# A change to a kernel

A Trainium2 kernel in raw Bass. Each change is traced through the code before it is run; then its result is given, and at the end why.

## The inputs

The reference program's inputs, by name, type and shape:

~~~text
x: float32 [16, 256, 512]
ctx_1024: float32 [16, 256, 512]
mask_Bx1x1xS2_if1: int32 [16, 1, 1, 256]
mask_BxS2_bk0: bool [16, 256]
L0_xattn_Wv: float32 [512, 512]
L0_xattn_bv: float32 [512]
L0_xattn_Wk: float32 [512, 512]
L0_xattn_bk: float32 [512]
L0_xattn_Wq: float32 [512, 512]
L0_xattn_bq: float32 [512]
L0_xattn_Wo: float32 [512, 512]
L0_xattn_bo: float32 [512]
L0_ffn_w_gate: float32 [2048, 512]
L0_ffn_w_up: float32 [2048, 512]
L0_ffn_w_down: float32 [512, 2048]
L1_xattn_ln_g: float32 [512]
L1_xattn_ln_b: float32 [512]
L1_xattn_Wq: float32 [512, 512]
L1_xattn_Wkv: float32 [512, 1024]
L1_xattn_Wo: float32 [512, 512]
L1_ffn_w_gate: float32 [8, 512]
L1_ffn_w1: float32 [8, 512, 256]
L1_ffn_w2: float32 [8, 256, 512]
L1_ffn_w3: float32 [8, 512, 256]
L1_ffn_sw1: float32 [512, 512]
L1_ffn_sw2: float32 [512, 512]
L1_ffn_sw3: float32 [512, 512]
L1_ffn_expert_bias: float32 [8]
~~~

## The kernel

This version passes the check below. Parts that the changes do not touch are left out, as marked.

~~~python
import concourse.bass as bass
from concourse import mybir
from contextlib import ExitStack
F32 = mybir.dt.float32
F32R = mybir.dt.float32r
BF16 = mybir.dt.bfloat16
U32 = mybir.dt.uint32
ALU = mybir.AluOpType
ACT = mybir.ActivationFunctionType
AX = mybir.AxisListType
P = 128
BATCH, SEQ, DIM = 16, 256, 512
# ... lines 13 to 30 left out
    def plus(self, k):
        return Element(self.index, self.par + k, self.count, self.group)
    def has(self, k):
        return not isinstance(self.n, int) or self.n + k < self.count
# ... lines 35 to 53 left out
def rows_of(t, el, tiles=QT):
# ... lines 55 to 70 left out
    def count(self, kinds, u, el):
        def upto(n):
            return sum(v[0] in kinds for v, _ in self.order[:self.place[u, n] + 1])
        if isinstance(el.n, int):
            return upto(el.n)
        each = sum(v[0] in kinds for v in self.iteration)
        return el.n * each + (upto(self.MIDDLE) - self.MIDDLE * each)
    def before_in_bank(self, u, el):
        n = el.n if isinstance(el.n, int) else self.MIDDLE
        for v, m in reversed(self.order[:self.place[u, n]]):
            if self.bank(v, Element(0, m, self.batches)) == self.bank(u, el):
                return v, el.plus(m - n)
        return None, None
def attention_phase(nc, tag, heads, x_in, ctx_in, mask_in, mask_value, x_out, w_views, q_bias, k_bias,
                    v_bias, out_bias, ln_gain, ln_bias, spent=(), batches=BATCH):
    hd = DIM // heads
    hpg = P // hd
    GROUPS = KC
    pairs = heads // 2
    QUADS = heads // 4
    S_SETS = 4 // hpg
    sm_scale = float(hd) ** -0.5
    normed_twice = ln_gain is not None
    with ExitStack() as ctx:
        def sb(name, shape, dt=F32):
            return ctx.enter_context(nc.sbuf_tensor(f"{tag}_{name}", shape, dt))
        sems = []
        def sem(name):
            sems.append(ctx.enter_context(nc.semaphore(f"{tag}_{name}")))
            return sems[-1]
        def bank(name):
            return ctx.enter_context(nc.psum_tensor(f"{tag}_{name}", [P, 512], F32))
        wq, wk, wv, wo = [sb(w, [P, 2, KC, DIM], F32R) for w in ("wq", "wk", "wv", "wo")]
        ident = sb("ident", [P, P])
        cols = sb("cols", [P, 6, KC])
        BQ, BK, BV, GAIN, LBIAS = range(5)
        bo_row = sb("bo_row", [P, DIM])
        neg_half = sb("neg_half", [P, QT])
        xbuf = sb("xbuf", [P, 2, QT, DIM])
        cbuf = sb("cbuf", [P, 2, QT, DIM])
        resb = sb("resb", [P, 2, QT, DIM])
        mraw = sb("mraw", [P, 2, SEQ], mask_in.dtype)
        mbias = sb("mbias", [P, 2, SEQ])
        xn = sb("xn", [P, QT, DIM])
        stats = sb("stats", [P, QT, 6])
        mv = sb("mv", [P, QT, 2])
        ln = sb("ln", [P, 6, QT])
        xnT = sb("xnT", [P, 2, KC, SEQ], F32R)
        cT = sb("cT", [P, 2, KC, SEQ], F32R)
        qT = sb("qT", [P, 2, 2, KC, SEQ], F32R)
        kT = sb("kT", [P, 2, 2, KC, SEQ], F32R)
        vb = sb("vb", [P, 2, QT, DIM])
        probs = sb("probs", [P, 4, 2, QT, SEQ])
        negm = sb("negm", [P, 4, 2, QT])
        ssum = sb("ssum", [P, 4, 2 * QT])
        rinv = sb("rinv", [P, 4, 2 * QT])
        pT = sb("pT", [P, 2, hpg, QT, SEQ])
        oT = sb("oT", [P, 2, 2, KC, SEQ], F32R)
        stage_q = probs[:, 2:4].rearrange("p s h t k -> p (s h t k)")
        stage_k = probs[:, 0:2].rearrange("p s h t k -> p (s h t k)")
        stage_v = vb[:].rearrange("p s t k -> p (s t k)")
        stage_o = pT[:].rearrange("p g h t k -> p (g h t k)")[:, 0:KC * DIM]
        view_q, view_k, view_v, view_o = w_views
        WEIGHTS = {"Wv": (0, view_v, stage_v, wv), "Wk": (1, view_k, stage_k, wk), "Wq": (2, view_q, stage_q, wq),
                   "Wo": (3, view_o, stage_o, wo)}
        s_bank = [bank(f"s{i}") for i in range(4)]
        x_bank = [bank("x0"), bank("x1")]
        pt_bank = bank("pt")
        o_bank = bank("o")
        w_loaded = [sem(f"w_loaded{i}") for i in range(4)]
        (cols_loaded, ident_zero, consts_ready, w_gained, w_hi, w_lo, qbias_mm, cols_ready,
         x_loaded0, x_loaded1, c_loaded0, c_loaded1, m_loaded0, m_loaded1, r_loaded0, r_loaded1,
         stored0, stored1, bn_done, stats_ready, ln_step, xn_ready, mbias_ready, res_ready,
         x_done, hi_done, lo_done, v_done, s_done, ttr_done, exp_done, recip_done, even_normed, odd_normed,
         pt_done, even_out, odd_out, pv_done, othi_done, otlo_done, out_done) = [sem(s) for s in (
             "cols_loaded ident_zero consts_ready w_gained w_hi w_lo qbias_mm cols_ready "
             "x_loaded0 x_loaded1 c_loaded0 c_loaded1 m_loaded0 m_loaded1 r_loaded0 r_loaded1 "
             "stored0 stored1 bn_done stats_ready ln_step xn_ready mbias_ready res_ready "
             "x_done hi_done lo_done v_done s_done ttr_done exp_done recip_done even_normed odd_normed "
             "pt_done even_out odd_out pv_done othi_done otlo_done out_done").split()]
# ... lines 151 to 157 stand in the diff
        else:
            SLOTS = [[["tc0", "tc1"], ["tx0", "tx1"], ["k0a", "k0b", "q0a", "q0b"], ["o0a", "o0b"]],
                     [["o1a", "o1b"], ["k1a", "k1b"], ["q1a", "q1b", "v0a"], ["v0b", "v1a", "v1b"]]]
        BEHIND = ("o0", "o1")
        def finished(parts):
            return [u.rstrip("b") for u in parts if u[-1] != "a"]
        UNITS = [u for quad in SLOTS for parts in quad for u in finished(parts)]
        ALL, SPLIT = "tvkqo", "tkq"
        PROLOGUE = ["Wv", "tc0", "tc1", "Wk", "v0", "v1", "tx0", "Wq", "tx1", "k0", "k1", "Wo", "q0", "q1"]
        PE_PROLOGUE = ["tc0", "tc1", "Wv", "v0", "v1", "tx0", "Wk", "tx1", "Wq", "k0", "k1", "q0", "q1", "Wo"]
        FIRST_UNITS = [u for u in PE_PROLOGUE if u not in WEIGHTS]
        units = UnitOrder(FIRST_UNITS, UNITS, BEHIND, batches)
        NCOLS = sum(b is not None for b in (q_bias, k_bias, v_bias, ln_gain, ln_bias, out_bias))
        def bank_of(el, u):
            return x_bank[units.bank(u, el)]
        def owner(el, u):
            return el.plus(units.offset(u))
        def exists(el, u):
            n = el.n
            return not isinstance(n, int) or 0 <= n + units.offset(u) < batches
        def has_before(el):
            return not isinstance(el.n, int) or el.n > 0
        def next_quad(el, q):
# ... lines 181 to 187 stand in the diff
            if back == 0:
                return el, 2 * q
            return (el, 2 * q - 1) if q > 0 else (el.plus(-1), GROUPS - 1)
        def feature_rows(u):
            bias = {"q": BQ, "k": BK}[u[0]]
            if (q_bias is None and not normed_twice) if u[0] == "q" else k_bias is None:
                bias = None
            return [2 * int(u[1]), 2 * int(u[1]) + 1], bias
        def slot_of(q, h):
            return 2 * (q % 2) + h // 2
        with nc.Block() as block:
            @block.sync
            def _(sp):
                def load_weight(name):
                    n, view, stage, _ = WEIGHTS[name]
                    sp.dma_start(stage.rearrange("p (k n) -> p k n", k=KC), view.rearrange("(k p) n -> p k n", p=P)) \
                      .then_inc(w_loaded[n], 16)
                def load_columns():
                    for n, b in enumerate((q_bias, k_bias, v_bias, ln_gain, ln_bias)):
                        if b is not None:
                            sp.dma_start(cols[:, n, :], b.rearrange("(k p) -> p k", p=P),
                                         allow_slow_non_contiguous=True).then_inc(cols_loaded, 16)
                    if out_bias is not None:
                        sp.dma_start(bo_row[:], out_bias.rearrange("(a n) -> a n", a=1).broadcast_to([P, DIM])) \
                          .then_inc(cols_loaded, 16)
                def load(el):
                    xs, cs = rows_of(x_in, el), rows_of(ctx_in, el)
                    ms = mask_in[bass.ds(el.n, 1), :].broadcast_to([P, SEQ])
                    wait_apart(sp, xn_ready, (el.n - 1) * QT)
                    sp.dma_start(xbuf[:, el.par], xs).then_inc(x_loaded[el.par], 16)
                    wait_apart(sp, x_done, units.count(ALL, "tc1", el.plus(-2)))
                    sp.dma_start(cbuf[:, el.par], cs).then_inc(c_loaded[el.par], 16)
                    wait_apart(sp, mbias_ready, el.n - 1)
                    sp.dma_start(mraw[:, el.par], ms).then_inc(m_loaded[el.par], 16)
                def load_first(dst, src, par, done):
                    sp.dma_start(dst[:, par], rows_of(src, Element(0, par, batches))).then_inc(done[par], 16)
                def store(el):
                    dst = rows_of(x_out, el)
                    wait_apart(sp, out_done, (el.n + 1) * QT)
                    sp.dma_start(dst, resb[:, el.par]).then_inc(stored[el.par], 16)
                load_first(cbuf, ctx_in, 0, c_loaded)
                load_weight("Wv")
                load_first(xbuf, x_in, 0, x_loaded)
                load_columns()
                load_weight("Wk")
                load_weight("Wq")
                load_first(xbuf, x_in, 1, x_loaded)
                load_first(cbuf, ctx_in, 1, c_loaded)
                for par in range(2):
                    sp.dma_start(mraw[:, par], mask_in[par:par + 1, :].broadcast_to([P, SEQ])).then_inc(m_loaded[par], 16)
                load_weight("Wo")
                load_first(resb, x_in, 0, r_loaded)
                def iteration(el):
                    if el.has(2):
                        load(el.plus(2))
                    nxt, prev = el.plus(1), el.plus(-1)
                    if has_before(el):
                        store(prev)
                    if el.has(1):
                        rs = rows_of(x_in, nxt)
                        if has_before(el):
                            wait_apart(sp, stored[prev.par], prev.dma())
                        sp.dma_start(resb[:, nxt.par], rs).then_inc(r_loaded[nxt.par], 16)
                run_elements(sp, batches, iteration)
                store(Element(0, batches - 1, batches))
                for par in range(2):
                    sp.wait_ge(stored[par], batches // 2 * 16)
            @block.gpsimd
            def _(pool):
                clear_semaphores(nc, spent)
                nc.gpsimd.memset(ident[:], 0.0).then_inc(ident_zero, 1)
                nc.gpsimd.memset(neg_half[:], -0.5).then_inc(consts_ready, 1)
                pool.wait_ge(ident_zero, 1)
                nc.gpsimd.affine_select(out=ident[:], in_=ident[:], compare_op=ALU.not_equal, fill=1.0, base=0,
                                        pattern=[[-1, P]], channel_multiplier=1).then_inc(consts_ready, 1)
                pool.wait_ge(consts_ready, 2)
                LN_STEPS = 9 if normed_twice else 4
                def normalise(el):
                    step = [0]
                    def chained(ins):
# ... lines 268 to 305 left out
                def iteration(el):
                    for q in range(QUADS):
                        ne, nq = next_quad(el, q)
                        for m in range(2) if nq > 0 or el.has(1) else ():
                            norm_probs(ne, nq, m)
                        if q == QUADS // 2 - 1 and el.has(2):
                            normalise(el.plus(2))
                        if q == QUADS - 1 and out_bias is not None:
                            add_out_bias(el)
                run_elements(pool, batches, iteration)
            @block.scalar
            def _(act):
                def hi_of_weight(name):
                    n, _, stage, w = WEIGHTS[name]
                    act.wait_ge(w_loaded[n], 16)
                    if name == "Wq" and normed_twice:
                        act.wait_ge(w_gained, KC)
                    nc.scalar.activation(w[:, HI].rearrange("p k n -> p (k n)"), stage, ACT.Copy).then_inc(w_hi, 1)
                    if name == "Wq" and normed_twice:
                        act.wait_ge(qbias_mm, 1)
                        nc.scalar.activation(cols[:, BQ], o_bank[:, 0:KC], ACT.Copy).then_inc(cols_ready, 1)
                        act.wait_ge(cols_ready, 1)
                    if name == "Wq":
                        act.wait_ge(cols_loaded, NCOLS * 16)
                def hi_of(el, u):
                    if u[0] == "o":
                        return
                    act.wait_ge(x_done, units.count(ALL, u, el))
                    src = bank_of(el, u)
                    t = int(u[-1])
                    if u[0] == "v":
                        nc.scalar.activation(vb[:, el.par, t], src[:], ACT.Copy).then_inc(v_done, 1)
                    elif u[0] == "t":
                        dst = {"c": cT, "x": xnT}[u[1]]
                        nc.scalar.activation(dst[:, HI, :, t * P:(t + 1) * P],
                                             src[:].rearrange("p (k n) -> p k n", k=KC), ACT.Copy) \
                            .then_inc(hi_done, 1)
                    else:
                        dst = {"q": qT, "k": kT}[u[0]]
                        fs, bias = feature_rows(u)
                        if bias is None:
                            nc.scalar.activation(dst[:, el.par, HI, fs[0]:fs[0] + 2].rearrange("p f n -> p (f n)"),
                                                 src[:], ACT.Copy).then_inc(hi_done, 1)
                        else:
                            for m, f in enumerate(fs):
                                last = nc.scalar.activation(dst[:, el.par, HI, f], src[:, m * SEQ:(m + 1) * SEQ],
                                                            ACT.Identity, bias=cols[:, bias, f:f + 1])
                            last.then_inc(hi_done, 1)
                def hi_of_slot(el, q, j):
                    for u in finished(SLOTS[q][j]):
                        if exists(el, u):
                            hi_of(owner(el, u), u)
                def exps(el, q, h):
                    s = slot_of(q, h)
                    for t in range(QT):
                        act.wait_ge(ttr_done, (el.n * heads + 4 * q + h) * QT + t + 1)
                        pr = probs[:, s, h % 2, t]
                        nc.scalar.activation(pr, pr, ACT.Exp, bias=negm[:, s, h % 2, t:t + 1], scale=-1.0,
                                             accum_out=ssum[:, s, QT * (h % 2) + t:QT * (h % 2) + t + 1]) \
                            .then_inc(exp_done, 1)
                def probs_out(el, q, j):
                    h = 4 * q + j
                    act.wait_ge(pt_done, el.n * heads + h + 1)
                    nc.scalar.activation(pT[:, (h // hpg) % 2, h % hpg].rearrange("p t n -> p (t n)"),
                                         pt_bank[:], ACT.Copy).then_inc(odd_out, 1)
                def attn_hi(el, g):
                    act.wait_ge(pv_done, el.n * GROUPS + g + 1)
                    if v_bias is None:
                        nc.scalar.activation(oT[:, el.par, HI, g], o_bank[:, 0:SEQ], ACT.Copy).then_inc(othi_done, 1)
                    else:
                        nc.scalar.activation(oT[:, el.par, HI, g], o_bank[:, 0:SEQ], ACT.Identity,
                                             bias=cols[:, BV, g:g + 1]).then_inc(othi_done, 1)
                def attn_hi_after(el, q, j):
                    if j in PV_AFTER:
                        ge, g = group_of(el, q, PV_AFTER[j])
                        if ge is el or has_before(el):
                            attn_hi(ge, g)
                for u in PROLOGUE:
                    if u in WEIGHTS:
                        hi_of_weight(u)
                    else:
                        hi_of(Element(0, 0, batches), u)
                for h in range(4):
                    exps(Element(0, 0, batches), 0, h)
                def iteration(el):
                    for q in range(QUADS):
                        ne, nq = next_quad(el, q)
# ... lines 393 to 401 stand in the diff
                        if more:
                            exps(ne, nq, 2)
                        attn_hi_after(el, q, 2)
                        if more:
                            exps(ne, nq, 3)
                        hi_of_slot(el, q, 2)
                        probs_out(el, q, 3)
                        hi_of_slot(el, q, 3)
                run_elements(act, batches, iteration)
                attn_hi(Element(0, batches - 1, batches), GROUPS - 1)
            @block.vector
            def _(dve):
                def lo_of_weight(name):
                    n, _, stage, w = WEIGHTS[name]
                    if name == "Wq" and normed_twice:
                        dve.wait_ge(w_loaded[n], 16)
                        dve.wait_ge(cols_loaded, NCOLS * 16)
                        dve.wait_ge(qbias_mm, 1)
                        for k in range(KC):
                            rows = stage[:, k * DIM:(k + 1) * DIM]
                            nc.vector.tensor_scalar(rows, rows, cols[:, GAIN, k:k + 1], None, ALU.mult) \
                                .then_inc(w_gained, 1)
                        dve.wait_ge(w_gained, KC)
                    dve.wait_ge(w_hi, n + 1)
                    nc.vector.tensor_tensor(w[:, LO].rearrange("p k n -> p (k n)"), stage,
                                            w[:, HI].rearrange("p k n -> p (k n)").bitcast(F32), ALU.subtract) \
                        .then_inc(w_lo, 1)
                    if name == "Wq" and normed_twice:
                        dve.wait_ge(cols_ready, 1)
                    if name == "Wq":
                        dve.wait_ge(cols_loaded, NCOLS * 16)
                def row_stats(el):
                    dve.wait_ge(x_loaded[el.par], el.dma())
                    wait_for(dve, xn_ready, el.n * QT)
                    for t in range(QT):
                        nc.vector.bn_stats(stats[:, t], xbuf[:, el.par, t]).then_inc(bn_done, 1)
                    wait_apart(dve, bn_done, (el.n + 1) * QT)
                    for t in range(QT):
                        last = nc.vector.bn_aggr(mv[:, t], stats[:, t])
                    last.then_inc(stats_ready, 1)
                def mask_bias(el):
                    dve.wait_ge(m_loaded[el.par], el.dma())
                    nc.vector.tensor_scalar(mbias[:, el.par], mraw[:, el.par], 0.0, mask_value,
                                            ALU.is_equal, ALU.mult).then_inc(mbias_ready, 1)
                def scores_out(el, q, h):
                    s = slot_of(q, h)
                    wait_apart(dve, s_done, (el.n * QUADS + q) * S_SETS + h * S_SETS // 4 + 1)
                    for t in range(QT):
                        nc.vector.tensor_tensor_reduce(
                            out=probs[:, s, h % 2, t], in0=s_bank[h][:, t * SEQ:(t + 1) * SEQ],
                            in1=mbias[:, el.par], scale=-sm_scale, scalar=BIG, op0=ALU.add, op1=ALU.min,
                            accum_out=negm[:, s, h % 2, t:t + 1]).then_inc(ttr_done, 1)
                def probs_out(el, q, j):
                    h = 4 * q + j
                    dve.wait_ge(pt_done, el.n * heads + h + 1)
                    nc.vector.tensor_copy(pT[:, (h // hpg) % 2, h % hpg].rearrange("p t n -> p (t n)"), pt_bank[:]) \
                        .then_inc(even_out, 1)
                def recip(el, q, m):
                    s, pair = slot_of(q, 2 * m), el.n * pairs + 2 * q + m
                    dve.wait_ge(exp_done, (pair + 1) * 2 * QT)
                    nc.vector.reciprocal(rinv[:, s], ssum[:, s]).then_inc(recip_done, 1)
                    dve.wait_ge(recip_done, pair + 1)
                    for t in range(QT):
                        pr = probs[:, s, 0, t]
                        last = nc.vector.tensor_scalar(pr, pr, rinv[:, s, t:t + 1], None, ALU.mult)
                    last.then_inc(even_normed, 1)
                def rows_out(el, t):
                    if out_bias is None:
                        dve.wait_ge(r_loaded[el.par], el.dma())
                    else:
                        dve.wait_ge(res_ready, (el.n + 1) * QT)
                    dve.wait_ge(x_done, units.count(ALL, f"o{t}", el))
                    nc.vector.tensor_tensor(resb[:, el.par, t], bank_of(el, f"o{t}")[:], resb[:, el.par, t], ALU.add) \
                        .then_inc(out_done, 1)
                def lo_of(el, u):
                    if u[0] == "v":
                        return
                    t = int(u[-1])
                    if u[0] == "o":
                        rows_out(el, t)
                        return
                    dve.wait_ge(hi_done, units.count(SPLIT, u, el))
                    src = bank_of(el, u)
                    if u[0] == "t":
                        dst = {"c": cT, "x": xnT}[u[1]]
                        cut = slice(t * P, (t + 1) * P)
                        nc.vector.tensor_tensor(dst[:, LO, :, cut], src[:].rearrange("p (k n) -> p k n", k=KC),
                                                dst[:, HI, :, cut].bitcast(F32), ALU.subtract).then_inc(lo_done, 1)
                        return
                    dst = {"q": qT, "k": kT}[u[0]]
                    fs, bias = feature_rows(u)
                    if bias is None:
                        hi, lo = (dst[:, el.par, part, fs[0]:fs[0] + 2].rearrange("p f n -> p (f n)")
                                  for part in (HI, LO))
                        nc.vector.tensor_tensor(lo, src[:], hi.bitcast(F32), ALU.subtract).then_inc(lo_done, 1)
                    else:
                        for m, f in enumerate(fs):
                            last = nc.vector.scalar_tensor_tensor(
                                dst[:, el.par, LO, f], src[:, m * SEQ:(m + 1) * SEQ], cols[:, bias, f:f + 1],
                                dst[:, el.par, HI, f].bitcast(F32), ALU.add, ALU.subtract)
                        last.then_inc(lo_done, 1)
                def lo_of_slot(el, q, j):
                    for u in finished(SLOTS[q][j]):
                        if exists(el, u):
                            lo_of(owner(el, u), u)
                def attn_lo(el, g):
                    dve.wait_ge(othi_done, el.n * GROUPS + g + 1)
                    if v_bias is None:
                        nc.vector.tensor_tensor(oT[:, el.par, LO, g], o_bank[:, 0:SEQ], oT[:, el.par, HI, g].bitcast(F32),
                                                ALU.subtract).then_inc(otlo_done, 1)
                    else:
                        nc.vector.scalar_tensor_tensor(oT[:, el.par, LO, g], o_bank[:, 0:SEQ], cols[:, BV, g:g + 1],
                                                       oT[:, el.par, HI, g].bitcast(F32), ALU.add, ALU.subtract) \
                            .then_inc(otlo_done, 1)
                def attn_lo_after(el, q, j):
                    if j in PV_AFTER:
                        ge, g = group_of(el, q, PV_AFTER[j])
                        if ge is el or has_before(el):
                            attn_lo(ge, g)
                row_stats(Element(0, 0, batches))
                for u in PROLOGUE:
                    if u in WEIGHTS:
                        lo_of_weight(u)
                    else:
                        lo_of(Element(0, 0, batches), u)
                mask_bias(Element(0, 0, batches))
                row_stats(Element(0, 1, batches))
                for h in range(4):
                    scores_out(Element(0, 0, batches), 0, h)
                for m in range(2):
                    recip(Element(0, 0, batches), 0, m)
                def iteration(el):
                    for q in range(QUADS):
# ... lines 535 to 549 stand in the diff
                        attn_lo_after(el, q, 1)
                        if more:
                            scores_out(ne, nq, 3)
                        probs_out(el, q, 2)
                        lo_of_slot(el, q, 1)
                        attn_lo_after(el, q, 2)
                        if more:
                            recip(ne, nq, 0)
                        lo_of_slot(el, q, 2)
                        if more:
                            recip(ne, nq, 1)
                        if q == QUADS // 2 - 1 and el.has(2):
                            row_stats(el.plus(2))
                run_elements(dve, batches, iteration)
                last = Element(0, batches - 1, batches)
                lo_of_slot(last, QUADS - 1, 3)
                attn_lo(last, GROUPS - 1)
                for t in range(QT):
                    rows_out(last, t)
            @block.tensor
            def _(pe):
                pe.wait_ge(consts_ready, 2)
                def weight_ready(name):
                    n, _, stage, _ = WEIGHTS[name]
                    if name == "Wq" and normed_twice:
                        pe.wait_ge(w_loaded[n], 16)
                        pe.wait_ge(cols_loaded, NCOLS * 16)
                        for f in range(KC):
                            for k in range(KC):
                                last = nc.tensor.matmul(o_bank[:, f:f + 1], stage[:, k * DIM + f * P:k * DIM + (f + 1) * P],
                                                        cols[:, LBIAS, k:k + 1], start=(k == 0), stop=(k == KC - 1))
                        last.then_inc(qbias_mm, 1)
                        pe.wait_ge(cols_ready, 1)
                    pe.wait_ge(w_lo, n + 1)
                def bank_free(el, u):
                    v, ve = units.before_in_bank(u, el)
                    if v is None:
                        return
                    if v[0] == "v":
                        pe.wait_ge(v_done, units.count("v", v, ve))
                    elif v[0] == "o":
                        pe.wait_ge(out_done, units.count("o", v, ve))
                    else:
                        pe.wait_ge(lo_done, units.count(SPLIT, v, ve))
                def use(el, u):
                    part, u = (u[-1], u[:-1]) if u[-1] in "ab" else ("", u)
                    halves = {"a": range(KC // 2), "b": range(KC // 2, KC), "": range(KC)}[part]
                    if part != "b":
                        bank_free(el, u)
                    dst, t = bank_of(el, u), int(u[-1])
                    if u[0] == "t":
                        if u[1] == "x":
                            pe.wait_ge(xn_ready, el.n * QT + t + 1)
                            src = xn[:, t]
                        else:
                            pe.wait_ge(c_loaded[el.par], el.dma())
                            src = cbuf[:, el.par, t]
                        for k in range(KC):
                            last = nc.tensor.transpose(dst[:, k * P:(k + 1) * P], src[:, k * P:(k + 1) * P], ident[:])
                    elif u[0] in "vo":
                        if u[0] == "v":
                            pe.wait_ge(lo_done, units.count(SPLIT, f"tc{t}", el))
                        src, w = (cT, wv) if u[0] == "v" else (oT[:, el.par], wo)
                        for k in halves:
                            if u[0] == "o" and t == 0:
                                pe.wait_ge(otlo_done, el.n * GROUPS + k + 1)
                            for a, b in TERMS:
                                last = nc.tensor.matmul(dst[:], src[:, a, k, t * P:(t + 1) * P], w[:, b, k],
                                                        start=(k == 0 and (a, b) == TERMS[0]),
                                                        stop=(k == KC - 1 and (a, b) == TERMS[-1]))
                    else:
                        w, src, need = (wq, xnT, "tx1") if u[0] == "q" else (wk, cT, "tc1")
                        pe.wait_ge(lo_done, units.count(SPLIT, need, el))
                        for m, f in enumerate(feature_rows(u)[0]):
                            if part == "ab"[1 - m]:
                                continue
                            for k in range(KC):
                                for a, b in TERMS:
                                    last = nc.tensor.matmul(dst[:, m * SEQ:(m + 1) * SEQ],
                                                            w[:, b, k, f * P:(f + 1) * P], src[:, a, k],
                                                            start=(k == 0 and (a, b) == TERMS[0]),
                                                            stop=(k == KC - 1 and (a, b) == TERMS[-1]))
                    if part != "a":
                        last.then_inc(x_done, 1)
                def use_slot(el, q, j):
                    for u in SLOTS[q][j]:
                        name = u.rstrip("ab")
                        if exists(el, name):
                            use(owner(el, name), u)
                def scores(el, q):
                    pe.wait_ge(lo_done, units.count(SPLIT, quad_needs(q), el))
                    wait_for(pe, ttr_done, (el.n * QUADS + q) * 4 * QT)
# ... lines 642 to 682 left out
                def iteration(el):
                    for q in range(QUADS):
                        ne, nq = next_quad(el, q)
                        for j in range(4):
                            transpose_probs(el, q, j)
                            if j == 0 and (nq > 0 or el.has(1)):
                                scores(ne, nq)
                            if j in PV_AFTER:
                                ge, g = group_of(el, q, PV_AFTER[j])
# ... lines 692 to 708 left out
        def sb(name, shape, dt=F32):
# ... lines 710 to 1103 left out
        def sb(name, shape, dt=F32):
# ... lines 1105 to 1418 left out
                before = rsb("before", [P, EXPERTS, EXPERTS])
# ... lines 1420 to 1423 left out
                row = rsb("row", [P, tiles, 2])
# ... lines 1425 to 1682 left out
        return nc.dram_tensor(name, shape, F32, kind="Internal").ap()
# ... lines 1684 to 1710 left out
~~~

## The check

Each version is built for the chip and then run in the instruction-level simulator with its race detector on. The run must end, and the outputs must be finite and agree with the reference within bounds. A version can fail by a data race, a semaphore race, a deadlock, NaN or inf, wrong values, a read of memory that it has not written, or a refusal by the build. The simulator fills memory that was never written with NaN and refuses most reads of bytes that still belong to an earlier tile.

## Change 1, to the kernel above

~~~diff
--- before.py
+++ after.py
@@ -151,7 +151,7 @@
         x_loaded, c_loaded = (x_loaded0, x_loaded1), (c_loaded0, c_loaded1)
         m_loaded, r_loaded, stored = (m_loaded0, m_loaded1), (r_loaded0, r_loaded1), (stored0, stored1)
         if QUADS == 4:
-            SLOTS = [[["tc0"], [], ["o0a", "o0b"], ["tc1", "o1a"]],
+            SLOTS = [[["tc0"], ["o0a"], ["o0b", "tc1"], ["o1a"]],
                      [["o1b"], ["tx0", "v0a"], ["v0b", "tx1"], ["k0a"]],
                      [["k0b"], ["q0a"], ["q0b"], ["v1a"]],
                      [["v1b"], ["k1a", "k1b"], ["q1a"], ["q1b"]]]
@@ -181,7 +181,7 @@
             return (el, q + 1) if q + 1 < QUADS else (el.plus(1), 0)
         def quad_needs(q):
             return "q" + str(q // 2 if QUADS == 4 else q)
-        PV_AFTER = {1: -1} if QUADS == 4 else {1: -1, 2: 0}
+        PV_AFTER = {0: -1} if QUADS == 4 else {1: -1, 2: 0}
         def group_of(el, q, back):
             if hpg == 4:
                 return (el, q - 1) if q > 0 else (el.plus(-1), GROUPS - 1)
@@ -393,9 +393,10 @@
                         more = nq > 0 or el.has(1)
                         if more:
                             exps(ne, nq, 0)
+                        probs_out(el, q, 1)
+                        attn_hi_after(el, q, 0)
+                        attn_hi_after(el, q, 1)
                         hi_of_slot(el, q, 0)
-                        probs_out(el, q, 1)
-                        attn_hi_after(el, q, 1)
                         if more:
                             exps(ne, nq, 1)
                         hi_of_slot(el, q, 1)
@@ -535,15 +536,17 @@
                         ne, nq = next_quad(el, q)
                         more = nq > 0 or el.has(1)
                         probs_out(el, q, 0)
+                        if q == QUADS - 1 and el.has(1):
+                            mask_bias(el.plus(1))
+                        if more:
+                            scores_out(ne, nq, 0)
                         if q > 0:
                             lo_of_slot(el, q - 1, 3)
                         elif has_before(el):
                             lo_of_slot(el.plus(-1), QUADS - 1, 3)
-                        if q == 0 and el.has(1):
-                            mask_bias(el.plus(1))
                         if more:
-                            scores_out(ne, nq, 0)
                             scores_out(ne, nq, 1)
+                        attn_lo_after(el, q, 0)
                         lo_of_slot(el, q, 0)
                         if more:
                             scores_out(ne, nq, 2)
~~~

### Trace

1. Hunks in order.
   - `SLOTS` for `QUADS == 4`: `o0a` moves to slot (0,1); `o0b` joins `tc1` in (0,2); `o1a` stays in (0,3). Touches `x_bank`, `x_done`, `out_done`.
   - `PV_AFTER` for `QUADS == 4`: key 1 becomes 0. Touches `o_bank`, `pv_done`, `othi_done`, `otlo_done`.
   - Scalar queue: `probs_out(el, q, 1)` and the `attn_hi_after` calls go ahead of `hi_of_slot(el, q, 0)`.
   - Vector queue: `mask_bias(el.plus(1))` moves from q == 0 to q == QUADS - 1; `scores_out(ne, nq, 0)` goes directly behind it, ahead of the old slot 3; `attn_lo_after(el, q, 0)` is added.

2. Slot order. The finished list for the first quad was tc0, o0, tc1, o1 and is again tc0, o0, tc1, then o1 from (1,0). The order from which `units.count` and `before_in_bank` are formed is therefore unchanged. `o0` now finishes in slot 2 instead of slot 2 (`o0b` was already there), and `tc1` moves from 3 to 2. Scalar and vector queues both walk `finished(SLOTS[q][j])`, so `x_done`, `hi_done` and `lo_done` counts follow the same order.

3. Can `o0a` wait for ever? It runs on the tensor queue at q = 0, j = 1 and needs `otlo_done` for k = 0 and 1 of the previous element, groups finished earlier. `o0b` at j = 2 needs k = 3. That group is the `PV_AFTER` one at q = 0, j = 0; vector does `attn_lo_after(el, 0, 0)` ahead of `lo_of_slot(el, 0, 0)`, and scalar does `attn_hi` after `probs_out(…, 1)`. The latter needs the j = 1 transpose, which is issued before `o0b`. No printed line closes a cycle.

4. Does the early `scores_out(ne, nq, 0)` wait on something behind it? Its scores are issued at j = 0. At q = 1, nq = 2 needs `q1`, whose low half vector makes through slot (3,3) during q = 0. At q = 3, nq = 0 needs `q0`, finished in (2,2). For `QUADS == 2`, `q1` finishes in (1,2), and slot (1,3) holds only v units, for which `lo_of` returns. These close. The internal waits of the PV matmuls and transposes are in omitted lines.

5. `mraw` reuse: the load of element n waits `mbias_ready` n - 1, that is, masks 0 to n - 2 done. For n = 2 this is 1, and mask 0 is made in the prologue. For n = 3 it is 2: mask 1 is now made in iteration 0 at q = QUADS - 1, and the load is in iteration 1. Buffer and progress both hold.

6. `mbias` read after write. In iteration 0, q = 3: `ne, nq` = (element 1, 0). Vector issues `mask_bias(el.plus(1))`, writing `mbias[:, 1]` with `.then_inc(mbias_ready, 1)`. The next vector compute instruction is the `tensor_tensor_reduce` of `scores_out(ne, 0, 0)` with `in1=mbias[:, el.par]`, par 1: the same 256 columns. Does something between them wait for the write? The only wait is `wait_apart(dve, s_done, (1 * 4 + 0) * S_SETS + 1)`. With heads 16, hpg is 4 and `S_SETS` is 1, so the value is 5.

7. Could `s_done` = 5 imply that the mask is finished? `scores` waits `lo_done` for `q0` and `ttr_done` at 4 * 4 * 2 = 32. Both were incremented by vector instructions issued before the mask, so the tensor queue can raise `s_done` with the mask still in flight. No vector wait on `mbias_ready` exists in the printed vector code. The Trainium skill on the Vector engine states that the drain between ops does not make a same-engine read-after-write safe, and that a semaphore or one intervening DVE op removes the stale read. Neither is here.

8. Was the old place covered? The mask was written at q = 0 and read at q = QUADS - 1, with waits such as `recip_done`, incremented by later vector instructions, in between. In the prologue `mask_bias` is followed by `row_stats`, whose `bn_done` wait trails later vector work. The moved call loses exactly that distance, in every middle iteration alike; in the last, `el.has(1)` is false.

9. The scalar move: `probs_out(1)` reads `pt_bank` behind `pt_done`, and `attn_hi` reads `o_bank` behind `pv_done`. `attn_hi_after(el, q, 1)` is empty for `QUADS == 4` and keeps its work for 2. Low parts wait on `othi_done`. Nothing fails there.

10. Weighing: the slots and queues appear to progress. The unordered write and read of `mbias[:, 1]` appear in the first iteration on every schedule, and the race detector should meet them before any value is compared. Forecast: a data race on `mbias`.

Verdict before the run: it fails with a data race (chance of passing: 8 in 100).

### Result

The version failed with a data race.

~~~text
RaceCondition: Single-core race (core 0)
READ(a_mbias) without proper synchronization with prior op WRITE(a_mbias) which is DVE instruction #135, but this READ is only synchronized with DVE instructions through #131.
Prior Instruction I-1857 : DVE TensorScalarPtr wait:S[a_m_loaded1]>=16 out=[dt.float32@a_mbias_set+256:[[512, 128], [1, 256]]] in=[dt.int32@a_mraw_set+256:[[512, 128], [1, 256]], 0, -100000000000000000000] op0=AluOpType.is_equal reverse0=False op1=AluOpType.mult reverse1=False apply_transpose=False is_tensor_scalar_addr=False is_scalar_tensor_tensor=False is_tensor_tensor_scan=False negate_second_output=False  update:S[a_mbias_ready]++1
Current Instruction I-1860 : DVE TENSOR_TENSOR_REDUCE_ADD_MIN out=[dt.float32@a_probs_set:[[4096, 128], [1, 256]], dt.float32@a_negm_set:[[16, 128], [1, 1]]] in=[dt.float32@a_s0_set:[[512, 128], [1, 256]], dt.float32@a_mbias_set+256:[[512, 128], [1, 256]], 300000000000000000000000000000000000000, -0.1767766952966369] isa_opcode=174 verify=True op_name=TENSOR_TENSOR_REDUCE_ADD_MIN rd1_en=True subdim=0 shape=CustomDveShape.TTSS imm2=0.0 row=1 perf_max=0 stateful=False 
~~~

## Trying a fix

Step 6 found this fault. The prior op, DVE #135 (I-1857), is its `mask_bias(el.plus(1))` write of `a_mbias_set+256`; the READ is I-1860, the first `tensor_tensor_reduce`, synchronized only through #131. The repair waits on `mbias_ready` inside `mask_bias`, covering the prologue call too.

~~~diff
--- before.py
+++ after.py
@@ -445,4 +445,5 @@
                     nc.vector.tensor_scalar(mbias[:, el.par], mraw[:, el.par], 0.0, mask_value,
                                             ALU.is_equal, ALU.mult).then_inc(mbias_ready, 1)
+                    wait_apart(dve, mbias_ready, el.n + 1)
                 def scores_out(el, q, h):
                     s = slot_of(q, h)
~~~

Mask n raises `mbias_ready` to n + 1, so the wait orders the write before every score read, with `n` an integer or a loop value. Its increment stands ahead of it on the vector queue, and its own input load is already required, so it adds no cycle. The count also suits the load's wait. The remaining risk is a fault in the moved slots or `attn_lo_after` behind left-out tensor lines; the printed orders close, so passing is likely. Chance of passing: 85 in 100.

The patched version passed the check.

The pass confirms that a wait on `mbias_ready` closes the race and that no second fault shows in the check; the patched version was not run on a chip. The patch cures the fault and keeps every line of the change. The vector queue now stops for the mask before it goes on, also in the prologue, where `row_stats` already waited on `bn_done`. The body of `wait_apart`, which the patch calls, is among the left-out lines.

## Why change 1 failed

The rule, from the check's message and the Trainium skill on the Vector engine, is that queue order and the drain do not make a same-engine read-after-write safe. Before the change, waits on later vector increments, such as `recip_done`, stood between the mask and its reader. The chip effect is unclear and not run: the skill's stale cases are a `[P,1]` statistic and the tail of a tile, while this read starts at the first of 256 columns.

The trace in hindsight. Steps 6 and 7 decided it, and both hold: the first finds no wait on the mask between write and read, and the second shows why `s_done` at 5 does not supply one. Recounted, (1 * 4 + 0) * 1 + 0 + 1 is 5 and 4 * 4 * 2 is 32. Step 1 has `o0b` join `tc1` in (0,2), but `o0b` stood there before and it is `tc1` that moved in. Step 2 lists `o1` in the old first quad, but `o1b` stood in (1,0) then as now. Steps 3, 4 and 7 lean partly on left-out tensor lines, such as the place of the PV matmuls and the increment of `s_done`. The patched version keeps the new `SLOTS`, `PV_AFTER`, scalar order and place of the mask and passed, which settles the deadlock questions of steps 3 and 4 for the checked run.

To carry over. When a vector instruction is moved closer to its reader on the same engine, look for a wait between the two that only the moved instruction or a later vector compute instruction can satisfy. A wait on another engine's increment helps if that engine itself waited, before it, for the write or for the increment of a later vector compute instruction.
